# A change to a kernel

A Trainium2 kernel in raw Bass for eight cores. Each change is traced through the code before it is run; then its result is given, and at the end why.

## The inputs

From the reference program:

~~~python
kernel_name = 'mk_seq_preln_d1_jaxref_1024_c8040d'
def setup_inputs(seed: int = 0):
    np.random.seed(seed)
    _w = jnp.asarray
    def _L0_attn_setup():
        import jax, jax.numpy as jnp
        import numpy as np
        HEAD = 8
        BLOCK = 64
        D_MODEL = 1024
        key = jax.random.key(seed)
        ks = jax.random.split(key, 9)
        d = D_MODEL
        s = 0.02
        return {'src': jax.random.normal(ks[0], (4, 4096, d), dtype=jnp.float32), 'Wq': jax.random.normal(ks[1], (d, d), dtype=jnp.float32) * s, 'bq': jax.random.normal(ks[2], (d,), dtype=jnp.float32) * s, 'Wk': jax.random.normal(ks[3], (d, d), dtype=jnp.float32) * s, 'bk': jax.random.normal(ks[4], (d,), dtype=jnp.float32) * s, 'Wv': jax.random.normal(ks[5], (d, d), dtype=jnp.float32) * s, 'bv': jax.random.normal(ks[6], (d,), dtype=jnp.float32) * s, 'Wo': jax.random.normal(ks[7], (d, d), dtype=jnp.float32) * s, 'bo': jax.random.normal(ks[8], (d,), dtype=jnp.float32) * s}
    _L0_attn_in = _L0_attn_setup()
    def _L0_ffn_setup():
        import jax, jax.numpy as jnp
        import numpy as np
        import math
        BETA = 0.9
        THRESHOLD = 1.0
        NUM_STEPS = 5
        ALPHA = 2.0
        @jax.custom_vjp
        def spike_fn(u):
            return (u > 0).astype(u.dtype)
        def _spike_fwd(u):
            return (spike_fn(u), u)
        def _spike_bwd(u, g):
            s = jnp.pi / 2.0 * ALPHA * u
            return (g * (ALPHA / 2.0) / (1.0 + s * s),)
        spike_fn.defvjp(_spike_fwd, _spike_bwd)
        key = jax.random.key(seed)
        k1, k2, k3 = jax.random.split(key, 3)
        n_embd = 1024
        x = jax.random.normal(k1, (4, 2048, n_embd), dtype=jnp.float32)
        W_fc = jax.random.normal(k2, (4 * n_embd, n_embd), dtype=jnp.float32) / math.sqrt(n_embd)
        W_proj = jax.random.normal(k3, (n_embd, 4 * n_embd), dtype=jnp.float32) / math.sqrt(4 * n_embd)
        return {'x': x, 'W_fc': W_fc, 'W_proj': W_proj}
    _L0_ffn_in = _L0_ffn_setup()
    _d = {
        "L0_attn_src": _L0_attn_in["src"],
        "L0_attn_Wq": _L0_attn_in["Wq"],
        "L0_attn_bq": _L0_attn_in["bq"],
        "L0_attn_Wk": _L0_attn_in["Wk"],
        "L0_attn_bk": _L0_attn_in["bk"],
        "L0_attn_Wv": _L0_attn_in["Wv"],
        "L0_attn_bv": _L0_attn_in["bv"],
        "L0_attn_Wo": _L0_attn_in["Wo"],
        "L0_attn_bo": _L0_attn_in["bo"],
        "L0_ffn_W_fc": _L0_ffn_in["W_fc"],
        "L0_ffn_W_proj": _L0_ffn_in["W_proj"],
    }
    _x0 = _d["L0_attn_src"]
    _d["L0_attn_src"] = jax.random.normal(jax.random.fold_in(jax.random.key(seed), 1), (8, 2048, 1024), dtype=_x0.dtype)
    del _x0
    return _d
~~~

## The kernel

This version passes the check below.

~~~python
from contextlib import ExitStack
import numpy as np
import concourse.bass as bass
import concourse.mybir as mybir
from concourse.bass_utils import run_bass_kernel_spmd
F32 = mybir.dt.float32
BF16 = mybir.dt.bfloat16
ALU = mybir.AluOpType
AX = mybir.AxisListType
ACT = mybir.ActivationFunctionType
T = 2048
D = 1024
F = 4096
DKS = float(128 ** (-0.5))
EPS = 1e-5
BETA = 0.9
THRESHOLD = 1.0
NUM_STEPS = 5
def spikes(y):
    f = np.float32
    mem, total = f(0.0), 0
    for _ in range(NUM_STEPS):
        reset = f(THRESHOLD) if mem - f(THRESHOLD) > 0 else f(0.0)
        mem = f(f(f(BETA) * mem) + y) - reset
        total += bool(mem - f(THRESHOLD) > 0)
    return total
def spike_levels():
    levels = []
    for k in range(1, NUM_STEPS + 1):
        lo, hi = np.float32(0.0), np.float32(4.0)
        while np.nextafter(lo, hi) < hi:
            mid = np.float32((np.float64(lo) + np.float64(hi)) / 2)
            if spikes(mid) >= k:
                hi = mid
            else:
                lo = mid
        levels.append(float(lo))
    return levels
def qk_keys(p, heads=range(8)):
    return [(kind, p, h) for h in heads for kind in "qk"]
def v_keys(p):
    return [("v", p, tt, half) for half in range(2) for tt in range(4)]
EARLY_UP = 21
def block_keys(b):
    if b == -1:
        return qk_keys(0)
    if b == 0:
        return qk_keys(1, range(4)) + v_keys(0) + qk_keys(1, range(4, 8)) + v_keys(1)
    if b < 3:
        return qk_keys(b + 1) + v_keys(b + 1)
    return [("up", 0, fc) for fc in range(EARLY_UP)]
BY_BLOCKS = (0, 3)
FIRST_SCORES = (-1, 10)
def scores_four(b, s):
    if (b, s) == FIRST_SCORES:
        return 0, 0
    return (b, s // 8) if b >= 0 and s in (0, 8) and (b, s) != (0, 0) else None
def softmax_pair(b, s):
    slots = [0, 4, 8, 12 if b == 0 else 11]
    return slots.index(s) if b >= 0 and s in slots else None
def turn_p_pair(b, s):
    slots = [2, 6, 10, 14 if b == 0 else 13] if b in BY_BLOCKS else [5, 9, 14, 17]
    return slots.index(s) if b >= 0 and s in slots else None
def values_four(b, s):
    slots = [16, 24] if b == 0 else [14 if b in BY_BLOCKS else 13, 18]
    return slots.index(s) if b >= 0 and s in slots else None
HALVED = 3
WARM, WARM_ASK, WARM_AGAIN = 30, 7, 6
def main_order():
    keys = []
    for b in range(-1, 4):
        keys += block_keys(b)
        if b >= 0:
            keys += [("o", b, tt, half) for tt in range(4) for half in range(2)]
    keys += [("up", 0, fc) for fc in range(EARLY_UP, 32)]
    for t in range(1, 4):
        keys += [("up", t, fc) for fc in range(32)]
    return {k: n for n, k in enumerate(keys)}
LN_STATS, LN_RSTD, LN_SCALE, LN_BLOCKS = 0, 1, 2, 3
EARLY_TURNS = (8, 11, 13, 15)
def ln_unit(b, s, step):
    if b == -1:
        return 4 + EARLY_TURNS.index(s - step + 3) if s - step + 3 in EARLY_TURNS else None
    first, apart = (13, 4) if b == 0 else (3, 4)
    n, rest = divmod(s - first - step, apart)
    return 4 * (b + 2) + n if b <= 2 and rest == 0 and 0 <= n < 4 else None
def ln_turn(b, s):
    return ln_unit(b, s, 3) if b == -1 else None
BY_DMA = 8
LAST = [(2, 0, 512), (2, 512, 512), (3, 0, 512), (3, 512, 256), (3, 768, 256)]
def turn_order():
    keys = [("x", 0)]
    for b in range(-1, 4):
        for s in range(len(block_keys(b))):
            if (i := ln_turn(b, s)) is not None:
                keys.append(("x", i))
            if b not in BY_BLOCKS and (j := turn_p_pair(b, s)) is not None:
                keys.append(("pt", b, j))
    return {k: n for n, k in enumerate(keys)}
def build_nc():
    nc = bass.Bass("TRN2", target_bir_lowering=False)
    x_h = nc.dram_tensor("x", [T, D], F32, kind="ExternalInput").ap()
    wq_h = nc.dram_tensor("Wq", [8, 128, 1024], F32, kind="ExternalInput").ap()
    wk_h = nc.dram_tensor("Wk", [8, 128, 1024], F32, kind="ExternalInput").ap()
    wv_h = nc.dram_tensor("Wv", [2, 128, 4096], F32, kind="ExternalInput").ap()
    wo_h = nc.dram_tensor("Wo", [128, 8192], F32, kind="ExternalInput").ap()
    bias_h = nc.dram_tensor("bqkv", [128, 24], F32, kind="ExternalInput").ap()
    bo_h = nc.dram_tensor("bo", [D], F32, kind="ExternalInput").ap()
    w1_h = nc.dram_tensor("Wfc", [8, 128, 4096], F32, kind="ExternalInput").ap()
    w2_h = nc.dram_tensor("Wpr", [8, 128, 4096], F32, kind="ExternalInput").ap()
    out_h = nc.dram_tensor("out", [T, D], F32, kind="ExternalOutput").ap()
    x2_h = nc.dram_tensor("x2", [T, D], F32, kind="Internal").ap()
    ctx = ExitStack()
    e = ctx.enter_context
    base = (nc.sbuf_base + 63) // 64 * 64
    def at(name, offset, cols, dtype):
        return nc.alloc_sbuf_tensor_at(name, [128, cols], dtype, offset=base + offset)
    W1A, WQ, WK, WV, WO = 0, 49152, 65536, 81920, 98304
    WORK = 114688
    wq_sb = at("wq_sb", WQ, 8192, BF16)
    wk_sb = at("wk_sb", WK, 8192, BF16)
    wv_sb = at("wv_sb", WV, 8192, BF16)
    wo_sb = at("wo_sb", WO, 8192, BF16)
    xnt = [at(f"xnt_{i}", WORK + 8192 * i, 4096, BF16) for i in range(2)]
    q_sb = at("q_sb", WORK + 16384, 4096, BF16)
    k_sb = at("k_sb", WORK + 24576, 4096, BF16)
    V_AT, ATTN_AT = WORK + 32768, WORK + 40960
    v_sb = at("v_sb", V_AT, 4096, BF16)
    attn_sb = at("attn_sb", ATTN_AT, 4096, BF16)
    p_sb = [at(f"p_sb_{i}", WORK + 57344 + 1024 * i, 512, BF16) for i in range(2)]
    pt_sb = [at(f"pt_sb_{i}", WORK + a, 512, BF16) for i, a in enumerate([59392, 60416, 58368, 96256])]
    bo_sb = at("bo_sb", WORK + 61440, 1024, F32)
    h_sb = [at(f"h_sb_{i}", WORK + 1024 * i, 512, BF16) for i in range(32)]
    xn2t = at("xn2t", WORK + 49152, 4096, BF16)
    blk = [at("blk_0", W1A + 32768, 4096, BF16), at("blk_1", WORK, 4096, BF16),
           at("blk_2", WORK + 57344, 4096, BF16)]
    w1_at = [W1A + 8192 * i for i in range(6)] + [WQ, WQ + 8192]
    w2_at = [WK, WK + 8192, WV, WV + 8192, V_AT, ATTN_AT, WO, WO + 8192]
    w1_sb = [at(f"w1_sb_{i}", a, 4096, BF16) for i, a in enumerate(w1_at)]
    w2_sb = [at(f"w2_sb_{i}", a, 4096, BF16) for i, a in enumerate(w2_at)]
    xs = [at(f"xs_{i}", W1A + 32768 + 4096 * i, 1024, F32) for i in range(4)]
    xl = [at(f"xl_{i}", WORK + 65536 + 4096 * i, 1024, F32) for i in range(2)]
    xr = [at(f"xr_{i}", WORK + 73728 + 4096 * i, 1024, F32) for i in range(4)]
    xn = [at(f"xn_{i}", WORK + 90112 + 2048 * i, 1024, BF16) for i in range(2)]
    e_sb = at("e_sb", WORK + 94208, 512, F32)
    acc_sb = at("acc_sb", WORK + 94208, 1024, BF16)
    SMALL = WORK + 97280
    ident = at("ident", SMALL, 128, BF16)
    bias_sb = at("bias_sb", SMALL + 256, 24, F32)
    bqs_sb = at("bqs_sb", SMALL + 352, 8, F32)
    eps_sb = at("eps_sb", SMALL + 384, 1, F32)
    stat = [at(f"stat_{i}", SMALL + 416 + 64 * i, 12, F32) for i in range(2)]
    mv = [at(f"mv_{i}", SMALL + 544 + 32 * i, 2, F32) for i in range(2)]
    lnv = [at(f"lnv_{i}", SMALL + 608 + 32 * i, 1, F32) for i in range(2)]
    rstd = [at(f"rstd_{i}", SMALL + 672 + 32 * i, 1, F32) for i in range(2)]
    nmax = at("nmax", SMALL + 736, 8, F32)
    ssum = at("ssum", SMALL + 768, 8, F32)
    rsum = at("rsum", SMALL + 800, 8, F32)
    table_sb = at("table_sb", SMALL + 832, 1, F32)
    ps_m = [e(nc.psum_tensor(f"ps_m{i}", [128, 512], F32)) for i in range(3)]
    ps_t = e(nc.psum_tensor("ps_t", [128, 1024], BF16))
    ps_y = [e(nc.psum_tensor(f"ps_y{i}", [128, 1024], F32)) for i in range(2)]
    ps_s = ps_y[0]
    ps_v = ps_y[1]
    ps_x = [None] + [y.bitcast(BF16) for y in (ps_y[0][:, 512:1024], ps_v[:, 0:512], ps_v[:, 512:1024])]
    def sem(name):
        return e(nc.semaphore(name))
    ld_xr = [sem(f"ld_xr{i}") for i in range(4)]
    ld_xs = [sem(f"ld_xs{i}") for i in range(4)]
    ld_xl = [sem(f"ld_xl{i}") for i in range(2)]
    ld_bias, ld_bo, ld_wo = sem("ld_bias"), sem("ld_bo"), sem("ld_wo")
    ld_wq = [sem(f"ld_wq{i}") for i in range(8)]
    ld_wk = [sem(f"ld_wk{i}") for i in range(8)]
    ld_wv = [sem(f"ld_wv{i}") for i in range(2)]
    ld_w1 = [sem(f"ld_w1{i}") for i in range(8)]
    ld_w2 = [sem(f"ld_w2{i}") for i in range(8)]
    st_x2 = [sem(f"st_x2{i}") for i in range(4)]
    st_out = [sem(f"st_out{i}") for i in range(4)]
    st_last = sem("st_last")
    full_m = [sem(f"full_m{i}") for i in range(3)]
    free_m = [sem(f"free_m{i}") for i in range(3)]
    full_t, free_t = sem("full_t"), sem("free_t")
    full_x, free_x = sem("full_x"), sem("free_x")
    ve_blk = sem("ve_blk")
    ld_turn = [sem(f"ld_turn{i}") for i in range(2)]
    full_s, free_s = sem("full_s"), sem("free_s")
    full_v, free_v = sem("full_v"), sem("free_v")
    full_y, free_y = sem("full_y"), sem("free_y")
    ac_ln, ac_rstd, ac_exp = sem("ac_ln"), sem("ac_rstd"), sem("ac_exp")
    ve_var, ve_xn, ve_p, ve_sq = sem("ve_var"), sem("ve_xn"), sem("ve_p"), sem("ve_sq")
    ve_pt = sem("ve_pt")
    ve_bqs, ve_eps, ve_out = sem("ve_bqs"), sem("ve_eps"), sem("ve_out")
    ve_c = sem("ve_c")
    gp_id, ve_zero, pe_warm = sem("gp_id"), sem("ve_zero"), sem("pe_warm")
    main_no = main_order()
    turn_no = turn_order()
    levels = spike_levels()
    def bank(key):
        return ps_m[main_no[key] % 3]
    def filled(key):
        return full_m[main_no[key] % 3], main_no[key] // 3 + 1
    def emptied(key):
        return free_m[main_no[key] % 3], main_no[key] // 3 + 1
    def p_buffer(p, j):
        return p_sb[0 if p in BY_BLOCKS else j % 2]
    def pt_buffer(p, j):
        return pt_sb[j if p in BY_BLOCKS else j % 2]
    def p_turned(p, j):
        if p in BY_BLOCKS:
            return ve_pt, 4 * BY_BLOCKS.index(p) + j + 1
        return free_t, turn_no[("pt", p, j)] + 1
    def scores_at(p, bl):
        return (bl % 2, bl // 2) if p in BY_BLOCKS else (bl // 4, bl % 4)
    def values_bank(h):
        return ps_v if h % 4 < 2 else ps_s
    def last_bank(piece):
        tt, first, n = piece
        return ps_m[0][:, 0:n] if piece == LAST[-1] else ps_y[tt % 2][:, first:first + n]
    def ln_source(i):
        if i < 4:
            return xr[i], (ld_xr[i], 16)
        if i < 8:
            return xs[i - 4], (ld_xs[i - 4], 16)
        return xl[i % 2], (ld_xl[i % 2], 64 * ((i - 8) // 2 + 1))
    def turned(i):
        return (full_x, i) if 1 <= i <= 3 else (full_t, turn_no[("x", i)] + 1)
    def turned_copied(i):
        return (free_x, i) if 1 <= i <= 3 else (free_t, turn_no[("x", i)] + 1)
    def turn_bank(i):
        return ps_x[i] if 1 <= i <= 3 else ps_t[:]
    def ln_tile(n):
        return xnt[n % 2] if n < 4 else xn2t
    def tokens(turned_tile, c, first, n):
        return turned_tile[:].rearrange("p (i c t) -> p i c t", i=4, c=8)[:, first:first + n, c, :]
    def tile_turned(n):
        if n < 2:
            return turned_copied(4 * n + 3)
        return ld_turn[n % 2], 256 * (n // 2)
    def blocks_of(n):
        return blk[0 if n < 4 else 1 if n == 4 else 2]
    def tensor_program(E):
        def turn_free(key):
            if turn_no[key] > 0:
                E.wait_ge(free_t, turn_no[key])
        def turn_x(i):
            E.wait_ge(ve_xn, i + 1)
            if i == 0:
                E.wait_ge(gp_id, 2)
            if i == 0 or i > 3:
                turn_free(("x", i))
            for c in range(8):
                m = E.transpose(turn_bank(i)[:, c * 128:(c + 1) * 128],
                                xn[i % 2][:, c * 128:(c + 1) * 128], ident[:])
            m.then_inc(turned(i)[0], 1)
        def main_free(key):
            if main_no[key] >= 3:
                E.wait_ge(free_m[main_no[key] % 3], main_no[key] // 3)
        def q_or_k(key):
            kind, p, h = key
            w_sb, loaded = (wq_sb, ld_wq) if kind == "q" else (wk_sb, ld_wk)
            if h == 0 and kind == "q":
                E.wait_ge(*tile_turned(p))
            if p == 0:
                E.wait_ge(loaded[h], 16)
            main_free(key)
            for c in range(8):
                k0 = h * 1024 + c * 128
                m = E.matmul(bank(key)[:], w_sb[:, k0:k0 + 128], tokens(xnt[p % 2], c, 0, 4),
                             start=(c == 0), stop=(c == 7))
            m.then_inc(filled(key)[0], 1)
        def q_or_k_half(key, half):
            kind, _, h = key
            w_sb, loaded = (wq_sb, ld_wq) if kind == "q" else (wk_sb, ld_wk)
            if half == 0:
                E.wait_ge(loaded[h], 16)
            if key == ("q", 0, 0):
                E.wait_ge(*turned_copied(2 * half))
                E.wait_ge(*turned_copied(2 * half + 1))
            for c in range(8):
                k0 = h * 1024 + c * 128
                m = E.matmul(bank(key)[:, half * 256:(half + 1) * 256], w_sb[:, k0:k0 + 128],
                             tokens(xnt[0], c, 2 * half, 2), start=(c == 0), stop=(c == 7))
            return m
        def v_group(key):
            _, p, tt, half = key
            if p == 0:
                E.wait_ge(ld_wv[half], 16)
            main_free(key)
            for c in range(8):
                k0 = half * 4096 + c * 512
                m = E.matmul(bank(key)[:],
                             xnt[p % 2][:, tt * 1024 + c * 128:tt * 1024 + (c + 1) * 128],
                             wv_sb[:, k0:k0 + 512], start=(c == 0), stop=(c == 7))
            m.then_inc(filled(key)[0], 1)
        def o_group(key):
            _, p, tt, half = key
            if tt == 0 and half == 0:
                E.wait_ge(free_v, 8 * p + 8)
                if p == 0:
                    E.wait_ge(ld_wo, 16 * 8)
            main_free(key)
            for h in range(8):
                k0 = h * 1024 + half * 512
                m = E.matmul(bank(key)[:], attn_sb[:, h * 512 + tt * 128:h * 512 + (tt + 1) * 128],
                             wo_sb[:, k0:k0 + 512], start=(h == 0), stop=(h == 7))
            m.then_inc(filled(key)[0], 1)
        def up_group(key):
            _, t, fc = key
            if fc == 0:
                E.wait_ge(*tile_turned(4 + t))
            if t == 0 and fc % 4 == 0:
                E.wait_ge(ld_w1[fc // 4], 16 * 4)
            main_free(key)
            for c in range(8):
                k0 = (fc % 4) * 1024 + c * 128
                m = E.matmul(bank(key)[:], w1_sb[fc // 4][:, k0:k0 + 128],
                             tokens(xn2t, c, 0, 4),
                             start=(c == 0), stop=(c == 7))
            m.then_inc(filled(key)[0], 1)
        def main(key):
            if key[0] in "qk":
                q_or_k(key)
            elif key[0] == "v":
                v_group(key)
            elif key[0] == "o":
                o_group(key)
            else:
                up_group(key)
        def scores(p, f):
            if f == 0 and p > 0:
                E.wait_ge(free_v, 8 * p)
            if p + f > 0:
                E.wait_ge(free_s, 4 * p + 2 * f)
            for h in range(4 * f, 4 * f + 4):
                E.wait_ge(*emptied(("q", p, h)))
                E.wait_ge(*emptied(("k", p, h)))
                for bl in sorted(range(8), key=lambda bl: scores_at(p, bl)):
                    half, col = scores_at(p, bl)
                    s0 = (h % 4) * 256 + col * 64
                    m = E.matmul(
                        ps_s[half * 64:half * 64 + 64, s0:s0 + 64],
                        q_sb[:, h * 512 + bl * 64:h * 512 + (bl + 1) * 64],
                        k_sb[:, h * 512 + bl * 64:h * 512 + (bl + 1) * 64],
                        start=True, stop=True)
                if h % 2 == 1:
                    m.then_inc(full_s, 1)
        def turn_p(p, j):
            E.wait_ge(ve_p, 4 * p + j + 1)
            turn_free(("pt", p, j))
            for i in range(4):
                m = E.transpose(ps_t[:, i * 128:(i + 1) * 128],
                                p_buffer(p, j)[:, i * 128:(i + 1) * 128], ident[:])
            m.then_inc(full_t, 1)
        def values(p, f):
            E.wait_ge(*p_turned(p, 2 * f + 1))
            E.wait_ge(*emptied(("v", p, 3, f)))
            if p + f > 0:
                E.wait_ge(free_v, 8 * p + 4 * f)
            E.wait_ge(free_s, 4 * p + 4)
            for h in range(4 * f, 4 * f + 4):
                for bl in range(8):
                    kb = (bl % 2) * 64
                    pt = pt_buffer(p, h // 2)[kb:kb + 64, :]
                    if p in BY_BLOCKS:
                        probs = pt.rearrange("p (b g t) -> p g b t", b=2, g=8)[:, (h % 2) * 4 + bl // 2, :, :]
                    else:
                        p0 = (h % 2) * 256 + (bl % 4) // 2 * 128 + (bl // 4) * 64
                        probs = pt[:, p0:p0 + 64]
                    o0 = (bl % 2) * 512 + (h % 2) * 256 + (bl // 2) * 64
                    v0 = (bl // 2) * 1024 + h * 128
                    m = E.matmul(values_bank(h)[:, o0:o0 + 64], v_sb[kb:kb + 64, v0:v0 + 128],
                                 probs, start=True, stop=True)
                if h % 2 == 1:
                    m.then_inc(full_v, 1)
        def y_free(t, tt):
            n = 4 * t + tt
            if n < 2:
                E.wait_ge(free_v, 32)
            else:
                E.wait_ge(free_y, n - 1)
        def down_step(out, t, tt, fc, first, n):
            if tt == 0 and first == 0:
                E.wait_ge(ve_sq, 32 * t + fc + 1)
                if t == 0 and fc % 4 == 0:
                    E.wait_ge(ld_w2[fc // 4], 16 * 4 if fc < 16 else 16)
            k0 = (fc % 4) * 1024 + first
            return E.matmul(out,
                            h_sb[fc][:, tt * 128:(tt + 1) * 128],
                            w2_sb[fc // 4][:, k0:k0 + n], start=(fc == 0), stop=(fc == 31))
        E.wait_ge(ve_zero, 1)
        for i in range(WARM):
            m = E.matmul(ps_m[2][:], attn_sb[:, 0:128], attn_sb[:, 0:512], start=True, stop=True)
            if i == WARM_ASK:
                m.then_inc(pe_warm, 1)
        turn_x(0)
        turn_x(1)
        for _ in range(WARM_AGAIN):
            E.matmul(ps_m[2][:], attn_sb[:, 0:128], attn_sb[:, 0:512], start=True, stop=True)
        for s, key in enumerate(block_keys(-1)[:HALVED]):
            q_or_k_half(key, 0)
            if s < 2:
                turn_x(2 + s)
        for b in range(-1, 4):
            for s, key in enumerate(block_keys(b)):
                if (i := ln_turn(b, s)) is not None:
                    turn_x(i)
                if b not in BY_BLOCKS and (j := turn_p_pair(b, s)) is not None:
                    turn_p(b, j)
                if (which := scores_four(b, s)) is not None:
                    scores(*which)
                if (f := values_four(b, s)) is not None:
                    values(b, f)
                if b == -1 and s < HALVED:
                    q_or_k_half(key, 1).then_inc(filled(key)[0], 1)
                else:
                    main(key)
            if b >= 0:
                for tt in range(4):
                    for half in range(2):
                        main(("o", b, tt, half))
        for fc in range(EARLY_UP, 32):
            main(("up", 0, fc))
        for t in range(4):
            if t > 0:
                for fc in range(32):
                    main(("up", t, fc))
            for tt in range(4):
                y_free(t, tt)
                if t == 3 and tt >= 2:
                    for piece in (piece for piece in LAST if piece[0] == tt):
                        if piece == LAST[-1]:
                            E.wait_ge(free_m[0], sum(n % 3 == 0 for n in main_no.values()))
                        for fc in range(32):
                            m = down_step(last_bank(piece), t, tt, fc, *piece[1:])
                        m.then_inc(full_y, 1)
                    continue
                for fc in range(32):
                    for half in range(2):
                        m = down_step(ps_y[tt % 2][:, half * 512:(half + 1) * 512],
                                      t, tt, fc, half * 512, 512)
                m.then_inc(full_y, 1)
    def scalar_program(E):
        def ln_rstd(i):
            E.wait_ge(ve_var, i + 1)
            E.activation(lnv[i % 2][:], mv[i % 2][:, 1:2], ACT.Ln,
                         bias=eps_sb[:, 0:1]).then_inc(ac_ln, 1)
            E.wait_ge(ac_ln, i + 1)
            E.activation(rstd[i % 2][:], lnv[i % 2][:], ACT.Exp, scale=-0.5).then_inc(ac_rstd, 1)
        def turn_copy(i):
            E.wait_ge(*turned(i))
            E.copy(ln_tile(i // 4)[:, i % 4 * 1024:(i % 4 + 1) * 1024],
                   turn_bank(i)).then_inc(turned_copied(i)[0], 1)
        def main(key):
            E.wait_ge(*filled(key))
            if key[0] == "q":
                h = key[2]
                if key == ("q", 0, 0):
                    E.wait_ge(ve_bqs, 1)
                    E.wait_ge(ld_bias, 16)
                m = E.activation(q_sb[:, h * 512:(h + 1) * 512], bank(key)[:], ACT.Identity,
                                 bias=bqs_sb[:, h:h + 1], scale=DKS)
            elif key[0] == "k":
                h = key[2]
                m = E.activation(k_sb[:, h * 512:(h + 1) * 512], bank(key)[:], ACT.Identity,
                                 bias=bias_sb[:, 8 + h:9 + h])
            elif key[0] == "v":
                v0 = key[2] * 1024 + key[3] * 512
                m = E.copy(v_sb[:, v0:v0 + 512], bank(key)[:])
            else:
                m = E.activation(h_sb[key[2]][:], bank(key)[:], ACT.Relu)
            m.then_inc(emptied(key)[0], 1)
        def exps(p, j):
            E.wait_ge(free_s, 4 * p + j + 1)
            E.activation(e_sb[:], e_sb[:], ACT.Exp).then_inc(ac_exp, 1)
        def store_x2(p, tt):
            for half in range(2):
                E.wait_ge(*emptied(("o", p, tt, half)))
            j = 4 * p + tt
            E.dma_start(out=x2_h[j * 128:(j + 1) * 128, :], in_=xr[tt][:]).then_inc(st_x2[tt], 16)
        def value_copy(p, h):
            E.wait_ge(full_v, 4 * p + h // 2 + 1)
            src = bass.AP(values_bank(h)[:].tensor, (h % 2) * 256,
                          [[1024, 128], [512, 2], [64, 4], [1, 64]])
            dst = bass.AP(attn_sb[:].tensor, h * 512, [[4096, 128], [64, 2], [128, 4], [1, 64]])
            E.activation(dst, src, ACT.Identity,
                         bias=bias_sb[:, 16 + h:17 + h]).then_inc(free_v, 1)
        E.dma_start(out=bias_sb[:], in_=bias_h).then_inc(ld_bias, 16)
        E.wait_ge(ve_eps, 1)
        E.activation(table_sb[:], eps_sb[:], ACT.Ln)
        ln_rstd(0)
        ln_rstd(1)
        turn_copy(0)
        turn_copy(1)
        ln_rstd(2)
        ln_rstd(3)
        turn_copy(2)
        turn_copy(3)
        for b in range(-1, 4):
            for s, key in enumerate(block_keys(b)):
                if (i := ln_turn(b, s)) is not None:
                    turn_copy(i)
                if (f := values_four(b, s)) is not None:
                    value_copy(b, 4 * f)
                    value_copy(b, 4 * f + 1)
                if (i := ln_unit(b, s, LN_RSTD)) is not None:
                    ln_rstd(i)
                if b < 1 or key[0] != "v":
                    main(key)
                if f is not None:
                    value_copy(b, 4 * f + 2)
                    value_copy(b, 4 * f + 3)
                if (j := softmax_pair(b, s)) is not None:
                    exps(b, j)
            if b >= 0:
                for tt in range(4):
                    store_x2(b, tt)
        for fc in range(EARLY_UP, 32):
            main(("up", 0, fc))
        for t in range(4):
            if t > 0:
                for fc in range(32):
                    main(("up", t, fc))
            if t < 3:
                i = 20 + 4 * t
                for j in range(4):
                    ln_rstd(i + j)
    def vector_program(E):
        steps = 0
        def chained(instruction):
            nonlocal steps
            steps += 1
            instruction.then_inc(ve_c, 1)
            return steps
        def ln_stats(i):
            src, loaded = ln_source(i)
            E.wait_ge(*loaded)
            chained(E.bn_stats(stat[i % 2][:, 0:6], src[:, 0:512]))
            n = chained(E.bn_stats(stat[i % 2][:, 6:12], src[:, 512:1024]))
            E.wait_ge(ve_c, n)
            E.bn_aggr(mv[i % 2][:], stat[i % 2][:]).then_inc(ve_var, 1)
        def ln_scale(i):
            src, _ = ln_source(i)
            E.wait_ge(ac_rstd, i + 1)
            if 2 <= i < BY_DMA + 2:
                E.wait_ge(*turned(i - 2))
            elif i >= BY_DMA + 2:
                E.wait_ge(ve_blk, i - 2 - BY_DMA + 1)
            E.tensor_scalar(xn[i % 2][:], src[:], mv[i % 2][:, 0:1], rstd[i % 2][:, 0:1],
                            ALU.subtract, ALU.mult).then_inc(ve_xn, 1)
        def ln_blocks(i):
            n, u = divmod(i, 4)
            if u == 0 and n in (3, 6, 7):
                E.wait_ge(*tile_turned(n - 1))
            E.wait_ge(ve_xn, i + 1)
            dst = blocks_of(n)[:].rearrange("p (a c u t) -> p c a u t", a=4, c=8, u=4)
            E.transpose(dst[:, :, :, u, :],
                        xn[i % 2][:].rearrange("p (c a t) -> p c a t", c=8, a=4)).then_inc(ve_blk, 1)
        def softmax_shift(p, j):
            s8 = ps_s[:, j % 2 * 512:(j % 2 + 1) * 512].rearrange("p (g k) -> p g k", g=8)
            E.wait_ge(full_s, 4 * p + j + 1)
            c = chained(E.tensor_reduce(nmax[:], s8, AX.X, ALU.max, negate=True))
            E.wait_ge(ve_c, c)
            E.tensor_tensor(e_sb[:].rearrange("p (g k) -> p g k", g=8), s8,
                            nmax[:].unsqueeze(2).broadcast_to([128, 8, 64]),
                            ALU.add).then_inc(free_s, 1)
        def softmax_scale(p, j):
            e8 = e_sb[:].rearrange("p (g k) -> p g k", g=8)
            E.wait_ge(ac_exp, 4 * p + j + 1)
            c = chained(E.tensor_reduce(ssum[:], e8, AX.X, ALU.add))
            E.wait_ge(ve_c, c)
            c = chained(E.reciprocal(rsum[:], ssum[:]))
            E.wait_ge(ve_c, c)
            if p in BY_BLOCKS and j > 0:
                E.wait_ge(*p_turned(p, j - 1))
            if p == 1 and j == 1:
                E.wait_ge(full_v, 4)
            E.tensor_tensor(p_buffer(p, j)[:].rearrange("p (g k) -> p g k", g=8), e8,
                            rsum[:].unsqueeze(2).broadcast_to([128, 8, 64]),
                            ALU.mult).then_inc(ve_p, 1)
        def p_turn(p, j):
            blocks = p_buffer(p, j)[:].rearrange("p (g b t) -> p g b t", g=8, b=2)
            turned = pt_buffer(p, j)[:].rearrange("p (b g t) -> p g b t", b=2, g=8)
            if p > 0:
                E.wait_ge(full_v, 4 * p)
            E.wait_ge(ve_p, 4 * p + j + 1)
            c = chained(E.transpose(turned, blocks))
            E.wait_ge(ve_c, c)
            for r in range(4):
                half, to = r % 2, r // 2 * 2 + 1 - r % 2
                m = E.transpose(turned[32 * to:32 * to + 32, :, half, :],
                                blocks[32 * r:32 * r + 32, :, 1 - half, :])
            m.then_inc(ve_pt, 1)
        def p_copy(p, j):
            E.wait_ge(full_t, turn_no[("pt", p, j)] + 1)
            E.tensor_copy(pt_buffer(p, j)[:], ps_t[:, 0:512]).then_inc(free_t, 1)
        def v_copy(key):
            _, p, tt, half = key
            E.wait_ge(*filled(key))
            v0 = tt * 1024 + half * 512
            E.tensor_copy(v_sb[:, v0:v0 + 512], bank(key)[:]).then_inc(emptied(key)[0], 1)
        def add_bo(p, tt):
            E.wait_ge(ld_xr[tt], 16 * (p + 1))
            if p == 0 and tt == 0:
                E.wait_ge(ld_bo, 16)
            return chained(E.tensor_tensor(xr[tt][:], xr[tt][:], bo_sb[:], ALU.add))
        def o_add(p, tt, added):
            E.wait_ge(ve_c, added)
            for half in range(2):
                key = ("o", p, tt, half)
                hs = slice(half * 512, (half + 1) * 512)
                E.wait_ge(*filled(key))
                E.tensor_tensor(xr[tt][:, hs], bank(key)[:], xr[tt][:, hs],
                                ALU.add).then_inc(emptied(key)[0], 1)
        def square(t, fc):
            E.wait_ge(*emptied(("up", t, fc)))
            E.tensor_tensor(h_sb[fc][:], h_sb[fc][:], h_sb[fc][:], ALU.mult).then_inc(ve_sq, 1)
        def spike_count(y, acc, x, before, last):
            if before > 0:
                E.wait_ge(ve_out, before)
            c = chained(E.tensor_single_scalar(acc, y, levels[0], ALU.is_gt))
            for level in levels[1:]:
                E.wait_ge(ve_c, c)
                m = E.scalar_tensor_tensor(acc, y, level, acc, ALU.is_gt, ALU.add)
                if level != levels[-1]:
                    c = chained(m)
            m.then_inc(free_y, 1)
            E.wait_ge(free_y, last)
            E.scalar_tensor_tensor(x, acc, 1.0 / NUM_STEPS, x, ALU.mult,
                                   ALU.add).then_inc(ve_out, 1)
        def outputs(t, tt):
            n = 4 * t + tt
            E.wait_ge(full_y, n + 1)
            E.wait_ge(ld_xr[tt], 16 * (5 + t))
            spike_count(ps_y[tt % 2][:], acc_sb[:], xr[tt][:], n, n + 1)
        E.memset(eps_sb[:], EPS).then_inc(ve_eps, 1)
        E.memset(attn_sb[:, 0:512], 0.0).then_inc(ve_zero, 1)
        ln_stats(0)
        ln_stats(1)
        ln_scale(0)
        ln_scale(1)
        ln_stats(2)
        ln_stats(3)
        ln_scale(2)
        ln_scale(3)
        E.wait_ge(ld_bias, 16)
        E.tensor_single_scalar(bqs_sb[:], bias_sb[:, 0:8], DKS, ALU.mult).then_inc(ve_bqs, 1)
        for b in range(-1, 4):
            keys = block_keys(b)
            added = {}
            for s, key in enumerate(keys):
                if (j := softmax_pair(b, s)) is not None:
                    softmax_shift(b, j)
                if (j := turn_p_pair(b, s)) is not None:
                    if b in BY_BLOCKS:
                        p_turn(b, j)
                    else:
                        p_copy(b, j)
                if (i := ln_unit(b, s, LN_SCALE)) is not None:
                    ln_scale(i)
                if b >= 0 and (i := ln_unit(b, s, LN_BLOCKS)) is not None:
                    ln_blocks(i)
                if (i := ln_unit(b, s, LN_STATS)) is not None:
                    ln_stats(i)
                if s > 0 and (j := softmax_pair(b, s - 1)) is not None:
                    softmax_scale(b, j)
                if b > 0 and key[0] == "v":
                    v_copy(key)
                if b == 3 and s > 0:
                    square(0, s - 1)
                if b >= 0 and s >= len(keys) - 4:
                    tt = s - (len(keys) - 4)
                    added[tt] = add_bo(b, tt)
            if b == 3:
                square(0, EARLY_UP - 1)
            if b >= 0:
                for tt in range(4):
                    o_add(b, tt, added[tt])
        for fc in range(EARLY_UP, 32):
            square(0, fc)
        for t in range(4):
            if t > 0:
                outputs(t - 1, 3)
                for fc in range(32):
                    square(t, fc)
            if t < 3:
                i = 20 + 4 * t
                ln_stats(i)
                ln_stats(i + 1)
                for j in (i, i + 1):
                    ln_scale(j)
                    ln_blocks(j)
                ln_stats(i + 2)
                outputs(t, 0)
                ln_scale(i + 2)
                ln_blocks(i + 2)
                ln_stats(i + 3)
                ln_scale(i + 3)
                ln_blocks(i + 3)
            else:
                outputs(t, 0)
            outputs(t, 1)
            if t < 3:
                outputs(t, 2)
        for n, (tt, first, cols) in enumerate(LAST):
            cs = slice(first, first + cols)
            E.wait_ge(full_y, 15 + n)
            E.wait_ge(ld_xr[tt], 16 * 8)
            spike_count(last_bank((tt, first, cols)), acc_sb[:, cs], xr[tt][:, cs],
                        max(14, 13 + n if n < 4 else 16), 15 + n)
    def gpsimd_program(E):
        def w_load(dst, src, done):
            E.dma_start(out=dst, in_=src).then_inc(done, 16)
        def store_out(t, tt):
            j = 4 * t + tt
            E.wait_ge(ve_out, j + 1)
            E.dma_start(out=out_h[j * 128:(j + 1) * 128, :], in_=xr[tt][:]).then_inc(st_out[tt], 16)
        def w_pieces(dst, src, done):
            for j in range(src.shape[1] // 1024):
                w_load(dst[:, j * 1024:(j + 1) * 1024], src[:, j * 1024:(j + 1) * 1024], done)
        def w1_load(i):
            w_pieces(w1_sb[i], w1_h[i], ld_w1[i])
        def w2_load(i):
            if i < 4:
                w_pieces(w2_sb[i], w2_h[i], ld_w2[i])
            else:
                w_load(w2_sb[i][:], w2_h[i], ld_w2[i])
        E.iota(ident[:], [[1, 128]], base=0, channel_multiplier=-1,
               allow_small_or_imprecise_dtypes=True).then_inc(gp_id, 1)
        E.wait_ge(gp_id, 1)
        E.tensor_single_scalar(ident[:], ident[:], 0.0, ALU.is_equal).then_inc(gp_id, 1)
        E.wait_ge(pe_warm, 1)
        for h in range(8):
            hs = slice(h * 1024, (h + 1) * 1024)
            if h >= 2:
                E.wait_ge(ld_wq[h - 2], 16)
            w_load(wq_sb[:, hs], wq_h[h], ld_wq[h])
            if h >= 2:
                E.wait_ge(ld_wk[h - 2], 16)
            w_load(wk_sb[:, hs], wk_h[h], ld_wk[h])
        for half in range(2):
            E.wait_ge(ld_wk[6 + half], 16)
            w_load(wv_sb[:, half * 4096:(half + 1) * 4096], wv_h[half], ld_wv[half])
        E.wait_ge(*filled(("v", 0, 0, 0)))
        w_pieces(wo_sb, wo_h, ld_wo)
        E.wait_ge(*filled(("q", 1, 4)))
        w1_load(0)
        E.wait_ge(*filled(("v", 1, 0, 0)))
        w1_load(1)
        E.wait_ge(*filled(("q", 2, 0)))
        w1_load(5)
        E.wait_ge(*filled(("q", 2, 4)))
        w1_load(2)
        E.wait_ge(*filled(("v", 2, 0, 0)))
        w1_load(3)
        E.wait_ge(*tile_turned(3))
        w1_load(4)
        E.wait_ge(*filled(("q", 3, 7)))
        w1_load(6)
        w1_load(7)
        E.wait_ge(*filled(("k", 3, 7)))
        w2_load(0)
        w2_load(1)
        E.wait_ge(*filled(("v", 3, 3, 1)))
        w2_load(2)
        w2_load(3)
        E.wait_ge(full_v, 16)
        w2_load(4)
        E.wait_ge(*filled(("o", 3, 3, 1)))
        w2_load(5)
        w2_load(6)
        w2_load(7)
        for t in range(3):
            for tt in range(4):
                store_out(t, tt)
    def sync_program(E):
        def rows(src, j):
            return src[j * 128:(j + 1) * 128, :]
        def xl_load(i):
            n, u = divmod(i, 4)
            if i >= 10:
                E.wait_ge(ve_xn, i - 1)
            src = (x_h if n < 4 else x2_h)[n % 4 * 512:(n % 4 + 1) * 512, :]
            if n >= 4:
                for tt in range(4):
                    E.wait_ge(st_x2[tt], 16 * (n - 3))
            for g in range(4):
                r = 128 * g + 32 * u
                E.dma_start(out=xl[i % 2][32 * g:32 * g + 32, :],
                            in_=src[r:r + 32, :]).then_inc(ld_xl[i % 2], 16)
        def xr_load(k, tt):
            src = rows(x_h, 4 * k + tt) if k < 4 else rows(x2_h, 4 * (k - 4) + tt)
            if 0 < k < 5:
                E.wait_ge(st_x2[tt], 16 * k)
            elif k > 4:
                E.wait_ge(st_out[tt], 16 * (k - 4))
            E.dma_start(out=xr[tt][:], in_=src).then_inc(ld_xr[tt], 16)
        def turn_tile(n):
            E.wait_ge(ve_blk, 4 * n + 4 - BY_DMA)
            if n < 4:
                E.wait_ge(*filled(("v", n - 2, 3, 1)))
            elif n > 4:
                E.wait_ge(*filled(("up", n - 5, 31)))
            dst = ln_tile(n)
            for i in range(4):
                for a in range(4):
                    E.dma_start(out=dst[32 * a:32 * a + 32, i * 1024:(i + 1) * 1024],
                                in_=blocks_of(n)[32 * i:32 * i + 32, a * 1024:(a + 1) * 1024]
                                ).then_inc(ld_turn[n % 2], 16)
        for tt in range(4):
            xr_load(0, tt)
        for i in range(4):
            E.wait_ge(ld_wk[i + 1], 16)
            E.dma_start(out=xs[i][:], in_=rows(x_h, 4 + i)).then_inc(ld_xs[i], 16)
        E.wait_ge(ld_wv[1], 16)
        E.dma_start(out=bo_sb[:], in_=bass.AP(bo_h.tensor, 0, [[0, 128], [1, 1024]])).then_inc(ld_bo, 16)
        xl_load(8)
        xl_load(9)
        for b in range(3):
            for i in (4 * b + 10, 4 * b + 11):
                xl_load(i)
            if b > 0:
                for tt in range(4):
                    xr_load(b, tt)
            for i in (4 * b + 12, 4 * b + 13):
                xl_load(i)
            turn_tile(b + 2)
        for tt in range(4):
            xr_load(3, tt)
        xl_load(22)
        xr_load(4, 0)
        E.wait_ge(ld_w2[7], 16)
        for tt in range(1, 4):
            xr_load(4, tt)
        xl_load(23)
        turn_tile(5)
        for t in range(1, 4):
            if t < 3:
                for i in (4 * t + 20, 4 * t + 21):
                    xl_load(i)
            for tt in range(4):
                xr_load(4 + t, tt)
            if t < 3:
                for i in (4 * t + 22, 4 * t + 23):
                    xl_load(i)
                turn_tile(5 + t)
        for tt in range(2):
            E.wait_ge(ve_out, 13 + tt)
            E.dma_start(out=rows(out_h, 12 + tt), in_=xr[tt][:]).then_inc(st_last, 16)
        for n, (tt, first, cols) in enumerate(LAST):
            cs = slice(first, first + cols)
            E.wait_ge(ve_out, 15 + n)
            E.dma_start(out=rows(out_h, 12 + tt)[:, cs], in_=xr[tt][:, cs]).then_inc(st_last, 16)
        for tt in range(4):
            E.wait_ge(st_out[tt], 16 * 3)
        E.wait_ge(st_last, 16 * 7)
    with nc.Block() as block:
        @block.tensor
        def _(E):
            tensor_program(E)
        @block.vector
        def _(E):
            vector_program(E)
        @block.scalar
        def _(E):
            scalar_program(E)
        @block.gpsimd
        def _(E):
            gpsimd_program(E)
        @block.sync
        def _(E):
            sync_program(E)
    ctx.close()
    return nc
_NC_CACHE = None
def get_nc():
    global _NC_CACHE
    if _NC_CACHE is None:
        _NC_CACHE = build_nc()
    return _NC_CACHE
def kernel(L0_attn_src, L0_attn_Wq, L0_attn_bq, L0_attn_Wk, L0_attn_bk,
           L0_attn_Wv, L0_attn_bv, L0_attn_Wo, L0_attn_bo,
           L0_ffn_W_fc, L0_ffn_W_proj):
    nc = get_nc()
    def f32(a):
        return np.asarray(a, dtype=np.float32)
    def whole(a):
        return np.ascontiguousarray(a)
    x = f32(L0_attn_src)
    def by_head(w):
        return whole(f32(w).reshape(8, 128, 8, 128).transpose(2, 1, 0, 3).reshape(8, 128, 1024))
    wv = f32(L0_attn_Wv).reshape(8, 128, 2, 512).transpose(2, 1, 0, 3).reshape(2, 128, 4096)
    wo = f32(L0_attn_Wo).reshape(8, 128, 1024).transpose(1, 0, 2).reshape(128, 8192)
    bias = np.stack([f32(b).reshape(8, 128) for b in (L0_attn_bq, L0_attn_bk, L0_attn_bv)])
    w1 = f32(L0_ffn_W_fc).reshape(8, 4, 128, 8, 128).transpose(0, 4, 1, 3, 2).reshape(8, 128, 4096)
    w2 = f32(L0_ffn_W_proj).reshape(1024, 8, 4, 128).transpose(1, 3, 2, 0).reshape(8, 128, 4096)
    common = {
        "Wq": by_head(L0_attn_Wq),
        "Wk": by_head(L0_attn_Wk),
        "Wv": whole(wv),
        "Wo": whole(wo),
        "bqkv": whole(bias.transpose(2, 0, 1).reshape(128, 24)),
        "bo": whole(f32(L0_attn_bo)),
        "Wfc": whole(w1),
        "Wpr": whole(w2),
    }
    in_maps = [dict(common, x=whole(x[c])) for c in range(8)]
    res = run_bass_kernel_spmd(nc, in_maps, core_ids=list(range(8)))
    return np.stack([res.results[c]["out"] for c in range(8)], axis=0)
~~~

## The check

Each version is built for the chip and then run in the instruction-level simulator with its race detector on. The run must end, and the outputs must be finite and agree with the reference within bounds. A version can fail by a data race, a semaphore race, a deadlock, NaN or inf, wrong values, a read of memory that it has not written, or a refusal by the build. The simulator fills memory that was never written with NaN and refuses most reads of bytes that still belong to an earlier tile. The race detector takes semaphore waits and drains, with what follows from them, as order. Queue order serves between TensorE's matmuls and transposes, except in the row-tile case below; on another engine it does not order a compute instruction's write after an earlier compute instruction's read, whatever the distance. It also counts as data races, when nothing orders them, two engines on one PSUM bank and 32-partition quadrant, reads included; two matmuls from different row tiles of one tiling mode into one bank and quadrant; and two Pool instructions in which different Q7 cores both read or both write the same 16 partitions, the cores being counted from each operand's start partition. A wait on an engine's compute instruction covers its earlier compute instructions. Most reads of SBUF or PSUM bytes last written under another tensor's name are refused, padding included.

## Change 1, to the kernel above

~~~diff
--- before.py
+++ after.py
@@ -49,7 +49,9 @@
     if b < 3:
         return qk_keys(b + 1) + v_keys(b + 1)
     return [("up", 0, fc) for fc in range(EARLY_UP)]
-BY_BLOCKS = (0, 3)
+BLOCK_PAIRS = (4, 2, 2, 4)
+def by_blocks(b, j):
+    return j < BLOCK_PAIRS[b]
 FIRST_SCORES = (-1, 10)
 def scores_four(b, s):
     if (b, s) == FIRST_SCORES:
@@ -59,10 +61,10 @@
     slots = [0, 4, 8, 12 if b == 0 else 11]
     return slots.index(s) if b >= 0 and s in slots else None
 def turn_p_pair(b, s):
-    slots = [2, 6, 10, 14 if b == 0 else 13] if b in BY_BLOCKS else [5, 9, 14, 17]
+    slots = [2, 6, 10, 14 if b == 0 else 13] if b in (0, 3) else [2, 6, 14, 17]
     return slots.index(s) if b >= 0 and s in slots else None
 def values_four(b, s):
-    slots = [16, 24] if b == 0 else [14 if b in BY_BLOCKS else 13, 18]
+    slots = [16, 24] if b == 0 else [14 if b == 3 else 15, 18]
     return slots.index(s) if b >= 0 and s in slots else None
 HALVED = 3
 WARM, WARM_ASK, WARM_AGAIN = 30, 7, 6
@@ -94,7 +96,7 @@
         for s in range(len(block_keys(b))):
             if (i := ln_turn(b, s)) is not None:
                 keys.append(("x", i))
-            if b not in BY_BLOCKS and (j := turn_p_pair(b, s)) is not None:
+            if (j := turn_p_pair(b, s)) is not None and not by_blocks(b, j):
                 keys.append(("pt", b, j))
     return {k: n for n, k in enumerate(keys)}
 def build_nc():
@@ -202,15 +204,15 @@
     def emptied(key):
         return free_m[main_no[key] % 3], main_no[key] // 3 + 1
     def p_buffer(p, j):
-        return p_sb[0 if p in BY_BLOCKS else j % 2]
+        return p_sb[0 if by_blocks(p, j) else j % 2]
     def pt_buffer(p, j):
-        return pt_sb[j if p in BY_BLOCKS else j % 2]
+        return pt_sb[j if by_blocks(p, j) else j % 2]
     def p_turned(p, j):
-        if p in BY_BLOCKS:
-            return ve_pt, 4 * BY_BLOCKS.index(p) + j + 1
+        if by_blocks(p, j):
+            return ve_pt, sum(BLOCK_PAIRS[:p]) + j + 1
         return free_t, turn_no[("pt", p, j)] + 1
-    def scores_at(p, bl):
-        return (bl % 2, bl // 2) if p in BY_BLOCKS else (bl // 4, bl % 4)
+    def scores_at(p, h, bl):
+        return (bl % 2, bl // 2) if by_blocks(p, h // 2) else (bl // 4, bl % 4)
     def values_bank(h):
         return ps_v if h % 4 < 2 else ps_s
     def last_bank(piece):
@@ -334,8 +336,8 @@
             for h in range(4 * f, 4 * f + 4):
                 E.wait_ge(*emptied(("q", p, h)))
                 E.wait_ge(*emptied(("k", p, h)))
-                for bl in sorted(range(8), key=lambda bl: scores_at(p, bl)):
-                    half, col = scores_at(p, bl)
+                for bl in sorted(range(8), key=lambda bl: scores_at(p, h, bl)):
+                    half, col = scores_at(p, h, bl)
                     s0 = (h % 4) * 256 + col * 64
                     m = E.matmul(
                         ps_s[half * 64:half * 64 + 64, s0:s0 + 64],
@@ -361,7 +363,7 @@
                 for bl in range(8):
                     kb = (bl % 2) * 64
                     pt = pt_buffer(p, h // 2)[kb:kb + 64, :]
-                    if p in BY_BLOCKS:
+                    if by_blocks(p, h // 2):
                         probs = pt.rearrange("p (b g t) -> p g b t", b=2, g=8)[:, (h % 2) * 4 + bl // 2, :, :]
                     else:
                         p0 = (h % 2) * 256 + (bl % 4) // 2 * 128 + (bl // 4) * 64
@@ -404,7 +406,7 @@
             for s, key in enumerate(block_keys(b)):
                 if (i := ln_turn(b, s)) is not None:
                     turn_x(i)
-                if b not in BY_BLOCKS and (j := turn_p_pair(b, s)) is not None:
+                if (j := turn_p_pair(b, s)) is not None and not by_blocks(b, j):
                     turn_p(b, j)
                 if (which := scores_four(b, s)) is not None:
                     scores(*which)
@@ -504,8 +506,7 @@
                     value_copy(b, 4 * f + 1)
                 if (i := ln_unit(b, s, LN_RSTD)) is not None:
                     ln_rstd(i)
-                if b < 1 or key[0] != "v":
-                    main(key)
+                main(key)
                 if f is not None:
                     value_copy(b, 4 * f + 2)
                     value_copy(b, 4 * f + 3)
@@ -570,10 +571,8 @@
             E.wait_ge(ve_c, c)
             c = chained(E.reciprocal(rsum[:], ssum[:]))
             E.wait_ge(ve_c, c)
-            if p in BY_BLOCKS and j > 0:
+            if by_blocks(p, j) and j > 0:
                 E.wait_ge(*p_turned(p, j - 1))
-            if p == 1 and j == 1:
-                E.wait_ge(full_v, 4)
             E.tensor_tensor(p_buffer(p, j)[:].rearrange("p (g k) -> p g k", g=8), e8,
                             rsum[:].unsqueeze(2).broadcast_to([128, 8, 64]),
                             ALU.mult).then_inc(ve_p, 1)
@@ -593,11 +592,6 @@
         def p_copy(p, j):
             E.wait_ge(full_t, turn_no[("pt", p, j)] + 1)
             E.tensor_copy(pt_buffer(p, j)[:], ps_t[:, 0:512]).then_inc(free_t, 1)
-        def v_copy(key):
-            _, p, tt, half = key
-            E.wait_ge(*filled(key))
-            v0 = tt * 1024 + half * 512
-            E.tensor_copy(v_sb[:, v0:v0 + 512], bank(key)[:]).then_inc(emptied(key)[0], 1)
         def add_bo(p, tt):
             E.wait_ge(ld_xr[tt], 16 * (p + 1))
             if p == 0 and tt == 0:
@@ -651,7 +645,7 @@
                 if (j := softmax_pair(b, s)) is not None:
                     softmax_shift(b, j)
                 if (j := turn_p_pair(b, s)) is not None:
-                    if b in BY_BLOCKS:
+                    if by_blocks(b, j):
                         p_turn(b, j)
                     else:
                         p_copy(b, j)
@@ -663,8 +657,6 @@
                     ln_stats(i)
                 if s > 0 and (j := softmax_pair(b, s - 1)) is not None:
                     softmax_scale(b, j)
-                if b > 0 and key[0] == "v":
-                    v_copy(key)
                 if b == 3 and s > 0:
                     square(0, s - 1)
                 if b >= 0 and s >= len(keys) - 4:
~~~

### Trace

1. The diff, hunk by hunk.
 - `BY_BLOCKS` becomes `BLOCK_PAIRS = (4, 2, 2, 4)` with `by_blocks(b, j)`. Pairs 0 and 1 of blocks 1 and 2 now turn on Vector; pairs 2 and 3 stay on TensorE.
 - `turn_p_pair`: slots for b = 1, 2 go from [5, 9, 14, 17] to [2, 6, 14, 17].
 - `values_four`: for b = 1, 2 the first slot goes from 13 to 15; b = 3 keeps 14.
 - `turn_order`: ("pt", 1 or 2, 0 or 1) disappear, so the `full_t`/`free_t` numbers shift.
 - `p_buffer`, `pt_buffer`, `p_turned`, `scores_at` go by pair; they touch `p_sb`, `pt_sb` and the `ve_pt` numbers.
 - `scores`, `values` and the tensor loop call the per-pair forms.
 - Scalar: `main(key)` is unconditional, so it now takes the V groups of b > 0.
 - `softmax_scale`: the wait `full_v >= 4` at (1, 1) goes, and the `p_turned` wait goes by pair.
 - Vector: `v_copy` and its call go; the turn branch goes by pair.

2. Numbering of `ve_pt`. `p_turned` returns `sum(BLOCK_PAIRS[:p]) + j + 1`. Block 0 gives 1 to 4, block 1 gives 5, 6, block 2 gives 7, 8, block 3 gives 9 to 12. `m.then_inc(ve_pt, 1)` fires once per `p_turn`, in the same order, 4 + 2 + 2 + 4 = 12. The counts agree.

3. Numbering of `free_t`. `turn_order` and the tensor loop use the same test, `not by_blocks(b, j)`, in the same slot order. After the x turns come pt(1,2), pt(1,3), pt(2,2), pt(2,3). Each has one `full_t` increment by `turn_p` and one `free_t` by `p_copy`, so nothing is skipped.

4. Scalar taking the V groups. Does any emptying of `ps_m` go missing or double? `v_copy` incremented `emptied(key)`; `main` increments the same semaphore through `m.then_inc(emptied(key)[0], 1)`, and its `key[0] == "v"` branch writes the same `v0` range. One increment per key remains.
 The write of `v_sb` for block p+1 follows readers in `values(p, 1)` at s = 18. V keys of b = 1 begin at s = 16. At s = 16 Scalar could write `v_sb[:, 0:512]`, half 0, tt 0, which heads 0 to 3 of block 1 read in `values(1, 0)`. Scalar ran `value_copy(1, 0)` and (1, 1) at s = 15, then `value_copy(1, 2)` and (1, 3), which wait `full_v >= 4 + 1 + 1`. That wait covers the second pair, so all of f = 0 is read by then. For half 1, s = 20 to 23 comes after s = 18's value copies, `full_v >= 8`. Ordered both ways.

5. The removed `full_v >= 4` wait. It guarded `p_sb[1]` (offset WORK+58368), which is the same memory as `pt_sb[2]`, read by `values(0, 1)`. Now `p_buffer(1, 1)` is `p_sb[0]`, and `p_sb[1]` is first written by `softmax_scale(1, 3)` at s = 12. Before that, Vector ran `p_turn(1, 0)` at s = 2, whose `if p > 0: E.wait_ge(full_v, 4 * p)` waits for 4. All values of block 0 are done by then.
 In the other direction, block 3 writes `pt_sb[2]` with `p_turn(3, 2)`, after `full_v >= 12`, long after `turn_p(2, 3)` read `p_sb[1]`. Every byte is rewritten under the new name before its read.

6. `p_sb[0]` reuse on Vector. `softmax_scale(1, 2)` at s = 9 overwrites `p_sb[0]`, read by the transposes of `p_turn(1, 1)` at s = 6, with no `p_turned` wait since `by_blocks(1, 2)` is false. Is the write ordered? `softmax_shift(1, 2)` at s = 8 chains a reduce and does `E.wait_ge(ve_c, c)`; a wait on a later Vector instruction covers the earlier transposes, so the order exists. `softmax_scale(2, 0)` follows `p_copy(1, 2)`, whose `full_t` wait covers the TensorE read.

7. Score layout. For p = 1 and 2, `scores_at(p, h, bl)` with h // 2 = 0, 1 gives the blocks layout and h // 2 = 2, 3 the other. Softmax acts per row and group in either; `values` picks `probs` by `by_blocks(p, h // 2)`, and turning uses the same pair index. The layouts match pair by pair.

8. `pt_sb` reuse inside a block. For p = 1, `pt_buffer` gives:
 - j = 0: `pt_sb[0]`, by `p_turn` at s = 2.
 - j = 1: `pt_sb[1]`, by `p_turn` at s = 6.
 - j = 2: `pt_sb[2 % 2]` = `pt_sb[0]`, by `p_copy` at s = 14.
 - j = 3: `pt_sb[1]`, by `p_copy` at s = 17.
 The readers: `values(1, 0)` takes heads 0 to 3, pairs 0 and 1, so it reads `pt_sb[0]` and `pt_sb[1]`, at s = 15. `values(1, 1)` reads the same buffers as pairs 2 and 3 at s = 18.
 Can `p_copy(1, 2)` overwrite `pt_sb[0]` before `values(1, 0)` reads pair 0? On TensorE, s = 14 runs `turn_p(1, 2)` and a main group; s = 15 runs `values(1, 0)`. Vector's `p_copy(1, 2)` has a single wait, `E.wait_ge(full_t, turn_no[("pt", p, j)] + 1)`, met by the last transpose of `turn_p(1, 2)`. That says nothing of matmuls issued after it. Previously values stood at 13 and the turn at 14, so `full_t` covered those reads; the new 15 inverts the pair.

9. Can another wait supply the order? `p_copy` comes right after the slot's start on Vector; the last `full_v` wait there is `full_v >= 4` from `p_turn(1, 0)` and (1, 1), but the readers raise it to 5 and 6. `ve_p`, `ac_exp` and `full_s` of pair 3 concern scores issued at s = 8.
 In the opposite direction, does `values(1, 0)` wait for the copy? It waits `ve_pt >= 6`, `emptied(("v", 1, 3, 0))` from block 0, `free_v >= 8`, `free_s >= 8`. The `free_s` of 8 comes from `softmax_shift(1, 3)` at s = 11, before the copy. The main group of s = 14 waits `free_m` from Scalar, and the Scalar instructions up to there depend on no later Vector step than about s = 12. On TensorE the first wait that covers the copy is `turn_free(("pt", 1, 3))` at s = 17, after the reads.
 So the Vector write of `pt_sb[0]` and the TensorE reads in `values(1, 0)` are unordered. The copy will usually land during the group of s = 14, before the reads, so heads 0 and 1 would also take pair 2's probabilities. Block 2 repeats this with `full_v` at 8.

10. Remaining: j = 3. `p_copy(1, 3)` follows `turn_p(1, 3)` at s = 17, after `values(1, 0)` at 15, so `full_t` covers the readers of `pt_sb[1]`. Block 3 has four separate buffers and `p_turn` waits `full_v >= 12`.
 Deadlock: `values(1, 0)` needs only items from s ≤ 11 and Scalar reaches its value copies after main of s = 14, so progress continues.

11. Weighing. The build has no new operand form to refuse, since the transposes and copies are as used before in other blocks. Steps 2 to 7 close. The fault of steps 8 and 9 holds on every schedule as a missing order; wrong values follow from the same place, but the race detector meets the unordered accesses to `pt_sb[0]` first, in block 1. The forecast is a data race.

Verdict before the run: it fails with a data race (chance of passing: 4 in 100).

### Result

The version failed with a data race.

~~~text
RaceCondition: Single-core race (core 0)
WRITE(pt_sb_0_55) without proper synchronization with prior op READ(pt_sb_0_55) which is PE instruction #889, but this WRITE is only synchronized with PE instructions through #880.
Prior Instruction I-1196 :  PE Matmult out=[dt.float32@ps_y1_set:[[1024, 128], [1, 64]]] in=[dt.bfloat16@pt_sb_0_55_set:[[512, 64], [256, 2], [1, 32]], dt.bfloat16@v_sb_51_set:[[4096, 64], [1, 128]]] start_tensor_calc=True stop_tensor_calc=True tile_size=(64, 128) tile_position=(0, 0) 
Current Instruction I-4777 : DVE TensorCopy out=[dt.bfloat16@pt_sb_0_55_set:[[512, 128], [1, 512]]] in=[dt.bfloat16@ps_t_set:[[1024, 128], [1, 512]]]  update:S[free_t]++1
~~~

## Trying a fix

Steps 8 and 9 found this fault. The `TensorCopy` is `p_copy(1, 2)` writing `pt_sb[0]`. PE #889 is a read in `values(1, 0)`, beyond #880, which its wait reaches. Slot 15 is at fault; slot 13 places those reads before `turn_p(1, 2)` in blocks 1 and 2.

~~~diff
--- before.py
+++ after.py
@@ -65,5 +65,5 @@
     return slots.index(s) if b >= 0 and s in slots else None
 def values_four(b, s):
-    slots = [16, 24] if b == 0 else [14 if b == 3 else 15, 18]
+    slots = [16, 24] if b == 0 else [14 if b == 3 else 13, 18]
     return slots.index(s) if b >= 0 and s in slots else None
 HALVED = 3
~~~

With the values at 13 and the turn at 14, the `full_t` wait of `p_copy(b, 2)` covers both reads of pairs 0 and 1. The values need `ve_pt` from slot 6 and `free_s` from slot 11, so no cycle appears. Scalar's value copies move along and still precede its V writes from slot 16. No buffer or count changes. What remains is a second fault hidden behind the first, which the recount of `p_sb` and `v_sb` did not find. Chance of passing: 94 in 100.

The patched version passed the check.

The run confirms that slot 13 removes the race and that no second fault stood behind it in the check; the patched version was not run on a chip. The patch cures the fault: `full_t` now covers the reads. One line mends block 2 too, and the run did not test the blocks apart. Given up is the move to slot 15, with its two extra slots between the shift at 11 and the values. `pt_sb[0]` stays shared between pairs 0 and 2 of a block, so its order there still rests on the slots together with the copy's `full_t` wait.

## Why change 1 failed

The deciding rule comes from the check: a wait on an engine's compute instruction covers that instruction and the engine's earlier compute instructions, and by itself none issued later. Before the change, values at 13 and the turn at 14 let the copy's `full_t` wait cover the reads, though no line stated that purpose.

The fault could show on a chip too: the Trainium skill's architecture page calls unsynced access by independent engines a real hazard. Wrong values there: not run.

The trace in hindsight. The forecast was right, by the right cause. Steps 8 and 9 decided it, and they hold: the buffer table, then the single wait set against the later slot. Recounted: `ve_pt` totals 12, `values(1, 0)` waits for `ve_pt` 6, `free_v` 8 and `free_s` 8, and the second pair's value copies wait for `full_v` 6. Step 9's "will usually land during the group of s = 14" is a timing guess that the message does not confirm: it gives the read in `values(1, 0)` as the prior instruction and the copy as the current one. The block 2 repeat was not reached.

To carry over. When slots of a hand-scheduled pipeline move, check for each reused buffer that its compute readers on another engine are still issued no later than the compute instruction of that engine whose semaphore the next writer waits on, or that some other chain of waits puts the write after them.
